# A change to a kernel

A Trainium2 kernel in raw Bass. Each change is traced through the code before it is run; then its result is given, and at the end why.

## The inputs

From the reference program:

~~~python
kernel_name = 'mk_xattn_ffn_d1_seqx_r2_6a9774'
~~~

The reference program's inputs, by name, type and shape:

~~~text
x: float32 [8, 512, 2048]
ctx_4096: float32 [8, 512, 2048]
L0_ffn_gate: float32 [8, 16]
L0_ffn_kernel: float32 [2048, 2048]
L0_ffn_bias: float32 [2048]
L0_ffn_lora_A: float32 [16, 32, 2048]
L0_ffn_lora_B: float32 [16, 2048, 32]
L0_ffn_lora_A_shared: float32 [32, 2048]
L0_ffn_lora_B_shared: float32 [2048, 32]
~~~

## The kernel

This version passes the check below. Parts that the changes do not touch are left out, as marked.

~~~python
from contextlib import ExitStack
import concourse.bass as bass
import numpy as np
from concourse import mybir
FP32 = mybir.dt.float32
FP16 = mybir.dt.float16
F32R = mybir.dt.float32r
U32 = mybir.dt.uint32
ALU = mybir.AluOpType
ACT = mybir.ActivationFunctionType
AXX = mybir.AxisListType.X
P = 128
B, L, D = 8, 512, 2048
TT = L // P
GC = 512
GPB = D // GC
NG = B * GPB
CT = GC // P
HALF = L // 2
TOPK = int(2 * np.log(L))
NT = B * TT
# ... lines 22 to 54 left out
def ahead(b, g, k):
    c = (g + k) // GPB
    return (b + c if c else b), (g + k) % GPB
def piece(b, g, h):
    return 2 * GPB * b + 2 * g + h - GPB * B
def later(b, i):
    return not (isinstance(b, int) and b == 0 and i == 0)
def build(nc, x, ctx, gate, w, bias, lora_ab, lora_as, lora_bsT, fwd_tab, inv_tab, eye, nyq_mask, fwd_pair, out):
    x2 = nc.dram_tensor("x2_scratch", [B, L, D + 1024], FP32).ap()[:, :, 0:D]
# ... lines 64 to 70 left out
    with ExitStack() as outer:
        def sb(name, shape, dt=FP32, where=outer):
            return where.enter_context(nc.sbuf_tensor(name, shape, dt))
        def sem(name, where=outer):
            return where.enter_context(nc.semaphore(name))
# ... lines 76 to 143 left out
        with ExitStack() as st:
# ... lines 145 to 161 left out
            eo = sb("eo", [P, CT, L], FP32, st)
            cr = sb("cr", [P, CT, L], FP32, st)
            wd = sb("wd", [P, CT, L], FP32, st)
            wt = sb("wt", [P, 2, CT, 4, P], FP16, st)
            m16 = sb("m16", [P, CT, 16], FP32, st)
            m12 = sb("m12", [P, CT, TOPK], FP32, st)
            nmax = sb("nmax", [P, CT], FP32, st)
            zsum = sb("zsum", [P, CT], FP32, st)
            rz = sb("rz", [P, CT], FP32, st)
            nyq = sb("nyq", [P, 1], FP32, st)
            wsum = sb("wsum", [P, KT], FP32, st)
            wtop = sb("wtop", [P, 4], FP32, st)
            rsum = sb("rsum", [P, TT], FP32, st)
            nm1 = sb("nm1", [P, TT], FP32, st)
            ssq = sb("ssq", [P, TT], FP32, st)
            eps1 = sb("eps1", [P, 1], FP32, st)
            ve1 = sb("ve1", [P, TT], FP32, st)
            bn1 = sb("bn1", [P, 2 * TT, TT * 6], FP32, st)
            mv1 = sb("mv1", [P, 2 * TT, 2], FP32, st)
            var_eps = sb("var_eps", [P, 2 * TT], FP32, st)
            negmean = sb("negmean", [P, 2 * TT], FP32, st)
            gsc = sb("gsc", [P, 1], FP32, st)
            wc = sb("wc", [P, D // 2], FP32, st)
            wch = sb("wch", [P, D // 2], FP16, st)
            ql = [xg[:, k, 2:4, :].rearrange("p t c -> p (t c)").bitcast(FP16).rearrange("p (t c) -> p t c", c=GC) for k in range(2)]
            w16 = [mi[:, 2 * k:2 * k + 2, :].rearrange("p a c -> p (a c)").bitcast(FP16).rearrange("p (j c) -> p j c", c=L) for k in range(2)]
            wcl = wc[:, :].bitcast(FP16)[:, 0:D // 2]
            ab_sum = ft[:, :, :, :].rearrange("p k s f -> p (k s f)")
            x_first = [mr[:, :, :].rearrange("p a c -> p (a c)"), mi[:, :, :].rearrange("p a c -> p (a c)"),
                       op[:, 0, :, :].rearrange("p a c -> p (a c)"), op[:, 1, :, :].rearrange("p a c -> p (a c)")]
            x_second = [a[:, :, :].rearrange("p a c -> p (a c)") for a in (wd, xv)] + [
                        spe[:, 1, :, :, :].rearrange("p a b c -> p (a b c)")[:, 0:D], spo[:, 1, :, :, :].rearrange("p a b c -> p (a b c)")]
            s_xs = [[sem(f"s_xs{i}{k}", st) for k in range(TT)] for i in range(2)]
            s_gate = sem("s_gate", st)
            gate_ok = sem("gate_ok", st)
            half_ok = sem("half_ok", st)
            var_ok = sem("var_ok", st)
            first_ok = sem("first_ok", st)
            top_spec = sem("top_spec", st)
            row_max = sem("row_max", st)
            top_read = sem("top_read", st)
            s_xr = sem("s_xr", st)
            s_xrow = sem("s_xrow", st)
            s_wc = sem("s_wc", st)
            tab_hi = sem("tab_hi", st)
            tab_lo = sem("tab_lo", st)
            q_norm = sem("q_norm", st)
            cols_ok = sem("cols_ok", st)
            u_sub = sem("u_sub", st)
            u_hi = sem("u_hi", st)
            u_lo = sem("u_lo", st)
            q_fold = sem("q_fold", st)
            q_hi = sem("q_hi", st)
            q_lo = sem("q_lo", st)
            q_spec = sem("q_spec", st)
            c_spec = sem("c_spec", st)
            a_spec = sem("a_spec", st)
            c_out = sem("c_out", st)
            v_out = sem("v_out", st)
            row_sum = sem("row_sum", st)
            row_mean = sem("row_mean", st)
            eps_ok = sem("eps_ok", st)
            cprod = sem("cprod", st)
            cp_sum = sem("cp_sum", st)
            cp_turn = sem("cp_turn", st)
            corr_spec = sem("corr_spec", st)
            corr_out = sem("corr_out", st)
            own = sem("own", st)
            max_ok = sem("max_ok", st)
            nmax_ok = sem("nmax_ok", st)
            top12_ok = sem("top12_ok", st)
            z_ok = sem("z_ok", st)
            rz_ok = sem("rz_ok", st)
            exp_ok = sem("exp_ok", st)
            w_scaled = sem("w_scaled", st)
            w_ready = sem("w_ready", st)
            s_wt = [[sem(f"s_wt{a}{k}", st) for k in range(2)] for a in range(2)]
            wt_hi = sem("wt_hi", st)
            wt_lo = sem("wt_lo", st)
            w_spec = sem("w_spec", st)
            oprod = sem("oprod", st)
            pair_sum = sem("pair_sum", st)
            op_sum = sem("op_sum", st)
            hi_sum = sem("hi_sum", st)
            out_spec = sem("out_spec", st)
            out_add = sem("out_add", st)
            row_used = sem("row_used", st)
            ve_ok = sem("ve_ok", st)
            rsn_ok = sem("rsn_ok", st)
            s_wx = sem("s_wx", st)
            wx_used = sem("wx_used", st)
            top_ok = sem("top_ok", st)
            topall_ok = sem("topall_ok", st)
            scale_ok = sem("scale_ok", st)
            wch_ok = sem("wch_ok", st)
            wcl_ok = sem("wcl_ok", st)
            with nc.Block() as block:
                @block.sync
                def _(sp):
                    def load_row(b, g):
                        if later(b, g):
                            sp.wait_ge(u_sub, 2 * (GPB * b + g))
                        load_v_row(sp, b, g)
                    def load_query(b, g):
                        sp.wait_ge(q_spec, 4 * (GPB * b + g) - 4)
                        load_x(sp, b, g)
                    def load_context(b, g):
                        sp.wait_ge(a_spec, 4 * (GPB * b + g) - 4)
                        load_ctx(sp, b, g)
                    def load_residual(b, g):
                        sp.dma_start(xv[:, :, :], x_g[b, :, :, g * GC:(g + 1) * GC]).then_inc(s_xr, 16)
                    def load_adapter(b, g):
                        n = GPB * b + g
                        if later(b, g):
                            sp.wait_ge(gate_ok, n)
                        sp.dma_start(wc[:, :], lora_ab[n]).then_inc(s_gate, 16)
                        sp.dma_start(gsc[:, :], gate[0, bass.ds(n, 1)].partition_broadcast(P)).then_inc(s_gate, 16)
                    def load_weights(b, g, h):
                        half_w, k = divmod(piece(b, g, h), KT)
                        sp.dma_start(wc[:, :], w_t[k, :, half_w * (D // 2):(half_w + 1) * (D // 2)]).then_inc(s_wc, 16)
                    def store_weights(b, g, h):
                        m = piece(b, g, h)
                        sp.wait_ge(wch_ok, m + 1)
                        sp.wait_ge(wcl_ok, m + 1)
                        half_w, k = divmod(m, KT)
                        half_cols = slice(half_w * (D // 2), (half_w + 1) * (D // 2))
                        sp.dma_start(w_pair[0, k, :, half_cols], wch[:, :]).then_inc(s_wst, 16)
                        sp.dma_start(w_pair[1, k, :, half_cols], wcl).then_inc(s_wst, 16)
                    def turn_weights(b, g):
# ... lines 291 to 301 stand in the diff
                        sp.wait_ge(row_used, NG - 2 * GPB)
                        sp.dma_start(xt[:, 0, :], x2_g[0, :, 0, :]).then_inc(s_xt[0], 16)
                        sp.dma_start(vl[:, :], ctx[0, L - 1, :].partition_broadcast(P)).then_inc(s_vl, 16)
                        sp.dma_start(xt[:, 1, :], x2_g[0, :, 1, :]).then_inc(s_xt[1], 16)
                    def first_chunk_of_w():
                        for part in range(2):
                            ks = slice(part * KT // 2, (part + 1) * KT // 2)
                            for a, dst in enumerate(("w_hi0", "w_lo0")):
                                sp.dma_start(early[dst][:, ks, :], w_pair[a, ks, :, 0:512].rearrange("k p o -> p k o")).then_inc(s_w[part], 16)
                    def step(b, g, more, lead, far, last, rows, convert):
                        n = GPB * b + g
                        if far:
                            load_row(*ahead(b, g, 3))
                            load_query(*ahead(b, g, 3))
                        if convert:
                            store_weights(b, g, 0)
                        if not convert:
                            sp.wait_ge(row_used, n + 1)
                            sp.dma_start(xrow[:, :], w_t[n]).then_inc(s_wx, 16)
                            load_adapter(b, g)
                        elif rows:
                            sp.wait_ge(row_used, n + 1)
                            nb, nt = ahead(b, g, 1)
                            sp.dma_start(xrow[:, :], x_g[nb + 2, :, nt, :]).then_inc(s_xrow, 16)
                        if convert:
                            sp.wait_ge(s_wst, 32 * piece(b, g, 0) + 32)
                            load_weights(b, g, 1)
                            if last and g == GPB - 2:
                                first_rows_of_x2()
                        if not last:
                            load_context(*ahead(b, g, 4))
                        if convert:
                            store_weights(b, g, 1)
                        if lead:
                            turn_weights(*ahead(b, g, 1))
                        if not convert:
                            sp.wait_ge(wx_used, n + 1)
                            nb, nt = ahead(b, g, 1)
                            sp.dma_start(xrow[:, :], x_g[nb + 2, :, nt, :]).then_inc(s_xrow, 16)
                        if convert:
                            if lead:
                                sp.wait_ge(s_wst, 32 * piece(b, g, 1) + 32)
                                load_weights(*ahead(b, g, 1), 0)
                                if last and g == GPB - 2:
                                    first_chunk_of_w()
                        sp.wait_ge(out_add, 4 * n + 4)
                        sp.dma_start(x2_g[b, :, :, g * GC:(g + 1) * GC], xv[:, :, :]).then_inc(s_st, 16)
                        if lead:
                            sp.wait_ge(s_st, 16 * n + 16)
                            load_residual(*ahead(b, g, 1))
                    sp.dma_start(ft[:, :, :, :], fwd_tab).then_inc(s_ft, 16)
                    sp.dma_start(nyq[:, :], nyq_mask).then_inc(s_ft, 16)
                    load_v_row(sp, 0, 0)
                    load_ctx(sp, 0, 0)
                    for t in range(TT):
                        sp.dma_start(x_first[t], x_g[0, :, t, :]).then_inc(s_xs[0][t], 16)
                    sp.dma_start(fp[:, :, :, :, :], fwd_pair).then_inc(s_tabs, 16)
                    load_row(0, 1)
                    load_ctx(sp, 0, 1)
                    sp.dma_start(it[:, :, :], inv_tab).then_inc(s_tabs, 16)
                    sp.dma_start(ident[:, :], eye).then_inc(s_tabs, 16)
                    for t in range(TT):
                        sp.dma_start(x_second[t], x_g[1, :, t, :]).then_inc(s_xs[1][t], 16)
                    sp.dma_start(xrow[:, :], x_g[2, :, 0, :]).then_inc(s_xrow, 16)
                    sp.wait_ge(a_spec, 4)
                    load_ctx(sp, 0, 2)
                    sp.wait_ge(q_spec, 4)
                    load_x(sp, 0, 2)
                    load_row(0, 2)
                    load_context(0, 3)
                    turn_weights(0, 0)
                    sp.wait_ge(var_ok, 2)
                    load_residual(0, 0)
                    for g in range(GPB):
                        step(0, g, True, True, True, False, True, False)
                    for b in range(1, B // 2):
# ... lines 378 to 381 left out
                    load_weights(B // 2, 0, 0)
                    for g in range(GPB):
                        step(B // 2, g, True, True, True, False, True, True)
                    for g in range(GPB):
                        step(B - 3, g, True, True, True, False, g < GPB - 1, True)
                    for g in range(GPB):
                        step(B - 2, g, True, True, True, False, False, True)
                    for g in range(GPB):
                        step(B - 1, g, g + 2 < GPB, g + 1 < GPB, g + 3 < GPB, True, False, True)
                @block.gpsimd
                def _(pool):
# ... lines 393 to 399 left out
                    def rest_of_u(b, g):
                        m, k = GPB * b + g, g % 2
                        for i, h in enumerate((1, 0)):
# ... lines 403 to 412 left out
                    def rest_of_q(b, g):
                        m, k = GPB * b + g, g % 2
                        pool.wait_ge(q_fold, 2 * m + 2)
                        for h, src in enumerate((qa[:, :, :], xg[:, k, 0:2, :])):
# ... lines 417 to 425 left out
                    def out_sums(b, g):
# ... lines 427 to 429 left out
                        for h, (re, im) in enumerate(((mr, mi), (wd, mr))):
# ... lines 431 to 467 left out
                    def step(b, g, more, lead, far, rows):
                        if more:
                            fold_q(*ahead(b, g, 2))
                        if lead:
                            corr_sums(*ahead(b, g, 1))
                        out_sums(b, g)
                        if far:
                            subtract_row(*ahead(b, g, 3))
                        if rows and g == GPB - 1:
                            next_rows(b)
                        if more:
                            rest_of_q(*ahead(b, g, 2))
                        if far:
                            rest_of_u(*ahead(b, g, 3))
# ... lines 482 to 497 left out
                    with pool.Fori(1, B // 2) as b:
                        for g in range(GPB):
                            step(b, g, True, True, True, True)
                    with pool.Fori(B // 2, B - 2) as b:
                        for g in range(GPB):
                            step(b, g, True, True, True, True)
                    for g in range(GPB):
                        step(B - 2, g, True, True, True, False)
                    for g in range(GPB):
                        if g == GPB - 1:
                            first_of_x2()
                        step(B - 1, g, g + 2 < GPB, g + 1 < GPB, g + 3 < GPB, False)
                @block.scalar
                def _(act):
# ... lines 512 to 525 left out
                            act.wait_ge(s_x[k], 16 * (2 * b + g // 2))
                        for t in range(TT):
                            if first:
                                act.wait_ge(s_xs[0][t], 16)
                            src = x_first[t][:, g * GC:(g + 1) * GC] if first else xg[:, k, t, :]
                            nc.scalar.activation(xg[:, k, t, :], src, ACT.Identity,
                                                 bias=nbb[:, t:t + 1], scale=rsb[:, t:t + 1]).then_inc(q_norm, 1)
                    def high_of_q(b, g):
                        m, k = GPB * b + g, g % 2
                        if later(b, g):
                            act.wait_ge(q_spec, 4 * m)
                        for h, src in enumerate((qa[:, :, :], xg[:, k, 0:2, :])):
                            act.wait_ge(q_fold, 2 * m + h + 1)
                            nc.scalar.activation(qh[:, 2 * h:2 * h + 2, :], src, ACT.Copy).then_inc(q_hi, 1)
                    def high_of_u(b, g, parts=(0, 1)):
                        m, k = GPB * b + g, g % 2
                        if later(b, g):
                            act.wait_ge(a_spec, 4 * m)
                        for i, h in enumerate((1, 0)):
                            if i not in parts:
                                continue
                            act.wait_ge(u_sub, 2 * m + i + 1)
                            nc.scalar.activation(uh[:, 2 * h:2 * h + 2, :], cg[:, k, 2 * h:2 * h + 2, :], ACT.Copy).then_inc(u_hi, 1)
                    def turn_row(b, g):
                        m = GPB * b + g
                        act.wait_ge(cp_sum, 2 * m + 2)
                        nc.scalar.activation(cp[0:1, EI, :], cp[0:1, EI, :], ACT.Copy, scale=-1.0).then_inc(cp_turn, 1)
                    def store_spectrum(b, g, which):
                        m, k = GPB * b + g, g % 2
                        spec, kept = ((a_spec, v_out), (c_spec, c_out))[which]
                        even, odd = TURN[0], TURN[2]
                        if later(b, g) and later(b, g - 1):
                            act.wait_ge(oprod, 8 * m - 12)
                        act.wait_ge(spec, 4 * m + 1)
                        nc.scalar.activation(spe[:, k, which, 0::2, :], ps[:, even, :].unsqueeze(1).broadcast_to([P, 2, GC]),
                                             ACT.Copy).then_inc(kept, 1)
                        act.wait_ge(spec, 4 * m + 2)
                        nc.scalar.activation(spe[:, k, which, 1, :], ps[:, even + 1, :], ACT.Copy, scale=nyq[:, 0:1]).then_inc(kept, 1)
                        act.wait_ge(kept, 4 * m + 1)
                        nc.scalar.activation(spe[0:1, k, which, 2, :], ps[0:1, even + 1, :], ACT.Copy).then_inc(kept, 1)
                        if later(b, g) and later(b, g - 1):
                            act.wait_ge(oprod, 8 * m - 8)
                        act.wait_ge(spec, 4 * m + 4)
                        nc.scalar.activation(spo[:, k, which, :, :], ps[:, odd:odd + 2, :], ACT.Copy, scale=(-1.0, 1.0)[which]).then_inc(kept, 1)
                    def corr_to_sbuf(b, g):
                        m = GPB * b + g
                        if later(b, g):
                            act.wait_ge(w_ready, 4 * m)
                        for j in range(CT):
                            act.wait_ge(corr_spec, 4 * m + j + 1)
                            nc.scalar.activation(eo[:, j, :], ps[:, TURN[j], :], ACT.Copy).then_inc(corr_out, 1)
                    def exponentials(b, g):
                        m = GPB * b + g
                        act.wait_ge(max_ok, m + 1)
                        nc.scalar.activation(nmax[:, :], m16[:, :, 0], ACT.Copy, scale=-1.0 / (QSCALE * TSCALE)).then_inc(nmax_ok, 1)
                        act.wait_ge(nmax_ok, m + 1)
                        for j in range(CT):
                            nc.scalar.activation(ps[:, j, :], cr[:, j, :], ACT.Exp, bias=nmax[:, j:j + 1],
                                                 scale=1.0 / (QSCALE * TSCALE)).then_inc(exp_ok, 1)
                    def sums_of_top(b, g):
                        m = GPB * b + g
                        act.wait_ge(top12_ok, m + 1)
                        for j in range(CT):
                            nc.scalar.activation(m12[:, j, :], m16[:, j, 0:TOPK], ACT.Exp, bias=nmax[:, j:j + 1],
                                                 scale=1.0 / (QSCALE * TSCALE), accum_out=zsum[:, j:j + 1]).then_inc(z_ok, 1)
                    def divide_w(b, g):
                        m = GPB * b + g
                        act.wait_ge(rz_ok, m + 1)
                        for j in range(CT):
                            act.wait_ge(exp_ok, 4 * m + j + 1)
                            nc.scalar.activation(ps[:, j, :], ps[:, j, :], ACT.Copy, scale=rz[:, j:j + 1]).then_inc(w_scaled, 1)
                    def high_of_w(b, g):
                        n = GPB * b + g
# ... lines 599 to 604 stand in the diff
                            act.wait_ge(s_wst, 32 * m)
                        else:
                            act.wait_ge(scale_ok, 1)
                        act.wait_ge(s_wc, 16 * m + 16)
                        nc.scalar.activation(wch[:, :], wc[:, :], ACT.Copy, scale=w_scale[:, 0:1]).then_inc(wch_ok, 1)
                    def sum_of_weights(b, g):
                        n = GPB * b + g
                        act.wait_ge(s_wx, 16 * n + 16)
                        nc.scalar.activation(xrow[:, :], xrow[:, :], ACT.Abs, accum_out=wsum[:, bass.ds(n, 1)]).then_inc(wx_used, 1)
                    def row_statistics(b, g):
                        n = GPB * b + g
                        if g == 0 and later(b, g):
                            act.wait_ge(rsn_ok, 2 * b)
                        act.wait_ge(s_xrow, 16 * n + 16)
                        nc.scalar.activation(xrow[:, :], xrow[:, :], ACT.Copy, accum_out=rsum[:, g:g + 1]).then_inc(row_sum, 1)
                        act.wait_ge(row_sum, n + 1)
                        nc.scalar.activation(nm1[:, g:g + 1], rsum[:, g:g + 1], ACT.Copy, scale=-1.0 / D).then_inc(row_mean, 1)
                        act.wait_ge(row_mean, n + 1)
                        nc.scalar.activation(xrow[:, :], xrow[:, :], ACT.Square, bias=nm1[:, g:g + 1], accum_out=ssq[:, g:g + 1]).then_inc(row_used, 1)
                        if g == GPB - 1:
                            act.wait_ge(row_used, n + 1)
                            nc.scalar.activation(ve1[:, :], ssq[:, :], ACT.Identity, bias=eps1[:, 0:1], scale=QSCALE ** -2 / D).then_inc(ve_ok, 1)
                    def step(b, g, more, lead, far, rows, convert, first=False):
                        if convert and not first:
                            weights_high(b, g, 0)
                        if more:
                            high_of_q(*ahead(b, g, 2))
                        if rows and not first:
                            row_statistics(b, g)
                        if lead:
                            turn_row(*ahead(b, g, 1))
                        if first:
                            weights_high(b, g, 0)
                            row_statistics(b, g)
                        if far:
                            normalise(*ahead(b, g, 3))
                        if lead:
                            corr_to_sbuf(*ahead(b, g, 1))
                        if more:
                            store_spectrum(*ahead(b, g, 2), 1)
                            store_spectrum(*ahead(b, g, 2), 0)
                        if convert:
                            weights_high(b, g, 1)
                        if lead:
                            exponentials(*ahead(b, g, 1))
                        if far:
                            high_of_u(*ahead(b, g, 3), (0,))
                        if lead:
# ... lines 653 to 658 stand in the diff
                            sum_of_weights(b, g)
                    act.wait_ge(s_ft, 32)
                    nc.scalar.activation(fth[:, :, :, :], ft[:, :, :, :], ACT.Copy).then_inc(tab_hi, 1)
                    nc.scalar.activation(fnh[:, :, :, :], ft[:, :, OR:OI + 1, :], ACT.Copy, scale=-1.0).then_inc(tab_hi, 1)
                    act.wait_ge(tab_lo, 1)
                    nc.scalar.activation(fnl[:, :, :, :], ftl[:, :, OR:OI + 1, :], ACT.Copy, scale=-1.0).then_inc(tab_hi, 1)
                    high_of_u(0, 0)
                    store_spectrum(0, 0, 1)
                    normalise(0, 0)
                    high_of_q(0, 0)
                    store_spectrum(0, 0, 0)
                    normalise(0, 1)
                    high_of_u(0, 1)
                    turn_row(0, 0)
                    high_of_q(0, 1)
                    corr_to_sbuf(0, 0)
                    act.wait_ge(var_ok, 2)
                    store_spectrum(0, 1, 1)
                    store_spectrum(0, 1, 0)
                    exponentials(0, 0)
# ... lines 679 to 690 stand in the diff
                        step(B // 2, g, True, True, True, True, True, g == 0)
                    for g in range(GPB):
                        step(B - 3, g, True, True, True, True, True)
                    for g in range(GPB):
                        step(B - 2, g, True, True, True, False, True)
                    for g in range(GPB):
                        step(B - 1, g, g + 2 < GPB, g + 1 < GPB, g + 3 < GPB, False, True)
                    act.wait_ge(vl_ok, 1)
                    act.wait_ge(nb_ok, 1)
                    nc.scalar.activation(h[:, :], xt[:, 0, :], ACT.Identity, bias=nb2[:, 0:1], scale=rs2[:, 0:1]).then_inc(h_ok, 1)
                    act.wait_ge(h_ok, 1)
                    act.wait_ge(corr_spec, 4 * NG)
                    for q in range(2):
                        if q:
                            act.wait_ge(s_hh, 16)
                        nc.scalar.activation(h16[:, :], h[:, q * D // 2:(q + 1) * D // 2], ACT.Copy).then_inc(hi_ok, 1)
                        act.wait_ge(hi_ok, q + 1)
                        act.dma_start_transpose(early["h_hi0"][:, q * KT // 2:(q + 1) * KT // 2, :], h16[:, :]).then_inc(s_hh, 16)
                        act.wait_ge(lo_ok, q + 1)
                        act.dma_start_transpose(early["h_lo0"][:, q * KT // 2:(q + 1) * KT // 2, :], h_rest[q]).then_inc(s_hl[q], 16)
                @block.tensor
                def _(pe):
                    def forward_u(kind, k, part, fresh):
                        for r in range(2):
                            row = 2 * part + r
                            if fresh or kind < OR:
                                high, rest = fth[:, r, kind, :], ftl[:, r, kind, :]
                            else:
                                high, rest = fnh[:, r, kind - OR, :], fnl[:, r, kind - OR, :]
                            for i, (tab, val) in enumerate(((high, uh[:, row, :]), (rest, uh[:, row, :]), (high, cgl[:, k, row, :]))):
                                last = nc.tensor.matmul(ps[:, TURN[kind], :], tab, val, start=(fresh and r == 0 and i == 0),
                                                        stop=(r == 1 and i == 2), skip_group_check=not fresh)
                        return last
                    def forward_pair(bank, kind, pair, part):
                        for k in range(2):
                            for i, (tab, val) in enumerate(((0, 0), (1, 0), (0, 1))):
                                last = nc.tensor.matmul(ps[:, bank, :], fp[:, tab, k, kind, :], pair[val][:, 2 * part + k, :],
                                                        start=(k == 0 and i == 0), stop=(k == 1 and i == 2))
                        return last
                    def c_spectrum(b, g):
                        m, k = GPB * b + g, g % 2
                        pe.wait_ge(u_lo, 2 * m + 1)
                        for i in range(4):
                            if later(b, g):
                                pe.wait_ge(corr_out, 4 * m - 3 + i)
                            forward_u(i, k, 1, True).then_inc(c_spec, 1)
                    def v_spectrum(b, g):
                        m, k = GPB * b + g, g % 2
                        pe.wait_ge(u_lo, 2 * m + 2)
                        for i in range(4):
                            pe.wait_ge(c_out, 4 * m + (1, 3, 4, 4)[i])
                            forward_u(i, k, 0, False).then_inc(a_spec, 1)
                    def q_spectrum(b, g):
                        m, k = GPB * b + g, g % 2
                        pe.wait_ge(q_lo, 2 * m + 2)
                        if later(b, g) and not later(b, g - 1):
                            pe.wait_ge(cprod, 4)
                        for i in range(4):
                            if later(b, g) and later(b, g - 1):
                                pe.wait_ge(out_add, 4 * m - 7 + i)
                            forward_pair(4 + i, i, (qh, ql[k]), i // 2).then_inc(q_spec, 1)
                    def forward_w(bank, kind, part):
                        dst = ps[:, bank, :].rearrange("p (j c) -> p j c", c=P)
                        for k in range(2):
                            for i, (tab, val) in enumerate(((0, 0), (1, 0), (0, 1))):
                                last = nc.tensor.matmul(dst, fp[:, tab, k, kind, :], wt[:, val, :, 2 * part + k, :],
                                                        start=(k == 0 and i == 0), stop=(k == 1 and i == 2))
                        return last
                    def top_to_row():
                        pe.wait_ge(top_ok, 1)
                        nc.tensor.transpose(ps[0:1, 3, 0:P], wtop[:, 0:1], ident[:, :]).then_inc(top_spec, 1)
                    def top_to_all():
                        pe.wait_ge(row_max, 1)
                        nc.tensor.matmul(ps[:, 3, P:P + 1], ones[0:1, :], wtop[0:1, 1:2], start=True, stop=True).then_inc(topall_ok, 1)
                    def weight_spectra(b, g, lead, scale):
                        n = GPB * b + g
                        pe.wait_ge(wt_lo, 4 * n + 4)
                        for a in range(2):
                            for k in range(2):
                                pe.wait_ge(s_wt[a][k], 16 * n + 16)
                        if scale:
                            top_to_row()
                        for i in range(4):
                            if scale and i == 1:
                                top_to_all()
                            if scale and i == 3:
                                pe.wait_ge(top_read, 1)
                            forward_w(i, (ER, EI)[i % 2], i // 2).then_inc(w_spec, 1)
                        if lead:
                            pe.wait_ge(cprod, 4 * n + 8)
                        else:
                            pe.wait_ge(out_add, 4 * n)
                        for i in range(4):
                            forward_w(4 + i, (OR, OI)[i % 2], i // 2).then_inc(w_spec, 1)
                    def correlation(b, g):
                        m = GPB * b + g
                        pe.wait_ge(cp_turn, m + 1)
                        if not later(b, g):
                            pe.wait_ge(v_out, 4)
                        for j in range(CT):
                            if later(b, g):
                                pe.wait_ge(oprod, 8 * m - (6 if j < 2 else 4))
                            for h in range(2):
                                for i in range(2):
                                    s = 2 * h + i
                                    last = nc.tensor.matmul(ps[:, TURN[j], h * HALF:(h + 1) * HALF], cp[:, s, j * P:(j + 1) * P],
                                                            it[:, s, :], start=(i == 0), stop=(i == 1))
                            last.then_inc(corr_spec, 1)
                    def output(b, g):
                        n = GPB * b + g
                        pe.wait_ge(hi_sum, 2 * n + 2)
                        for t in TURN:
                            pe.wait_ge(op_sum, 6 * n + (4 if t > 1 else 6))
                            for s in range(4):
                                last = nc.tensor.matmul(ps[:, 4 + TURN[t], :], it[:, s, (t % 2) * P:(t % 2 + 1) * P], op[:, t // 2, s, :],
                                                        start=(s == 0), stop=(s == 3))
                            last.then_inc(out_spec, 1)
                    def step(b, g, more, lead, scale=False):
                        if lead:
                            q_spectrum(*ahead(b, g, 1))
                        weight_spectra(b, g, lead, scale)
                        if lead:
                            correlation(*ahead(b, g, 1))
                        if more:
                            c_spectrum(*ahead(b, g, 2))
                            v_spectrum(*ahead(b, g, 2))
                        output(b, g)
                    pe.wait_ge(tab_hi, 3)
                    pe.wait_ge(tab_lo, 1)
                    c_spectrum(0, 0)
                    v_spectrum(0, 0)
                    pe.wait_ge(s_tabs, 48)
                    q_spectrum(0, 0)
                    correlation(0, 0)
                    c_spectrum(0, 1)
                    v_spectrum(0, 1)
                    for g in range(GPB):
                        step(0, g, True, True)
                    pe.wait_ge(eps_ok, 2)
                    for b in range(1, B // 2):
                        for g in range(GPB):
                            step(b, g, True, True)
                    for g in range(GPB):
                        step(B // 2, g, True, True, g == 0)
                    for b in range(B // 2 + 1, B - 1):
                        for g in range(GPB):
                            step(b, g, True, True)
                    for g in range(GPB):
                        step(B - 1, g, g + 2 < GPB, g + 1 < GPB)
                @block.vector
                def _(dve):
                    def corr_products(b, g):
                        m, k = GPB * b + g, g % 2
                        dve.wait_ge(v_out, 4 * m + 4)
                        dve.wait_ge(q_spec, 4 * m + 2)
                        nc.vector.tensor_tensor(eo[:, 0:2, :], ps[:, 4:6, :], spe[:, k, 0, 0:2, :], ALU.mult).then_inc(cprod, 1)
                        if later(b, g):
# ... lines 848 to 898 left out
                    def w_rest(b, g):
                        n = GPB * b + g
                        for j in range(CT):
                            dve.wait_ge(wt_hi, 4 * n + j + 1)
                            nc.vector.scalar_tensor_tensor(out=w16[1][:, j, :], in0=ps[:, j, :], scalar=WSCALE, in1=w16[0][:, j, :],
                                                           op0=ALU.mult, op1=ALU.subtract).then_inc(wt_lo, 1)
                    def products_even(b, g):
                        n, k = GPB * b + g, g % 2
                        split = "p (a r) c -> p a r c"
                        both = ps[:, 0:4, :].rearrange(split, a=2)
# ... lines 909 to 911 left out
                        dve.wait_ge(w_spec, 8 * n + 4)
                        nc.vector.tensor_tensor(mr[:, :, :].rearrange(split, a=2), both, spe[:, k, :, 0:2, :], ALU.mult).then_inc(oprod, 1)
                        nc.vector.tensor_tensor(mi[:, :, :].rearrange(split, a=2), both, spe[:, k, :, 1:3, :], ALU.mult).then_inc(oprod, 1)
                        nc.vector.tensor_tensor(mhr[:, :, :], ps[:, 0:2, :], spe[:, k, 1, 0:2, :], ALU.mult).then_inc(oprod, 1)
                        nc.vector.tensor_tensor(mhi[:, :, :], ps[:, 0:2, :], spe[:, k, 1, 1:3, :], ALU.mult).then_inc(oprod, 1)
                    def products_odd(b, g, lead):
                        n, k = GPB * b + g, g % 2
                        split = "p (a r) c -> p a r c"
                        both = ps[:, 4:8, :].rearrange(split, a=2)
                        dve.wait_ge(w_spec, 8 * n + 8)
                        nc.vector.tensor_tensor(wd[:, :, :].rearrange(split, a=2), both, spo[:, k, :, :, :], ALU.mult).then_inc(oprod, 1)
# ... lines 923 to 926 left out
                        nc.vector.tensor_tensor(mr[:, :, :].rearrange(split, a=2), both, spo[:, k, :, ::-1, :], ALU.mult).then_inc(oprod, 1)
# ... lines 928 to 934 left out
                    def top_lags(b, g, convert, adapter=None, output=None):
# ... lines 936 to 948 left out
                        for i, j in enumerate((1, 2, 3, 0)):
# ... lines 950 to 971 left out
                    def add_output(b, g, banks):
                        n = GPB * b + g
                        dve.wait_ge(s_xr, 16 * n + 16)
                        for i, t in enumerate(TURN):
# ... lines 976 to 999 left out
                    def step(b, g, lead, convert, first=False, last_sum=False):
                        if not convert and later(b, g):
                            add_adapter(*ahead(b, g, -1))
                        if first:
                            largest_of_row()
                        if lead:
                            corr_products(*ahead(b, g, 1))
# ... lines 1007 to 1016 left out
                        if lead:
                            top_lags(*ahead(b, g, 1), (b, g) if convert else None, (b, g) if last_sum else None, (b, g))
                            w_rest(*ahead(b, g, 1))
# ... lines 1020 to 1031 left out
                    for part, src in enumerate((qa[:, :, :], xg[:, 0, 0:2, :])):
# ... lines 1033 to 1043 left out
                    with dve.Fori(1, B // 2 - 1) as b:
                        for g in range(GPB):
                            step(b, g, True, False)
                    for g in range(GPB):
                        step(B // 2 - 1, g, True, False, False, g == GPB - 1)
                    largest_of_rows()
                    for g in range(GPB):
                        step(B // 2, g, True, True, g == 0)
                    with dve.Fori(B // 2 + 1, B - 1) as b:
                        for g in range(GPB):
                            step(b, g, True, True)
                    for g in range(GPB):
                        step(B - 1, g, g + 1 < GPB, True)
        mid.close()
        with ExitStack() as st:
# ... lines 1059 to 1110 left out
            with nc.Block() as block:
                out_t = out.rearrange("b (t p) c -> b p t c", p=P)
                @block.sync
                def _(sp):
# ... lines 1115 to 1139 left out
                    def load_w(c, part):
                        ks = slice(part * KT // 2, (part + 1) * KT // 2)
                        cols = slice(c * 512, (c + 1) * 512)
                        for a, dst in enumerate((w_hi[c], w_lo[c])):
# ... lines 1144 to 1159 left out
                    def step(b, t, more, gated):
# ... lines 1161 to 1172 left out
                        if more:
                            sp.wait_ge(s_out[t % 2], 16 * (2 * b + t // 2 + 1))
                            load(*ahead(b, t, 2))
                            if t == TT - 2 and not (isinstance(b, int) and b == B - 1):
# ... lines 1177 to 1180 left out
                    with sp.Fori(1, B - 1) as b:
                        for t in range(TT):
                            step(b, t, True, True)
                    for t in range(TT):
                        step(B - 1, t, t + 2 < TT, False)
# ... lines 1186 to 1188 left out
                def _(pool):
# ... lines 1190 to 1207 left out
                    with pool.Fori(1, B) as b:
# ... lines 1209 to 1212 left out
                def _(act):
# ... lines 1214 to 1250 left out
                    def step(b, t, more):
                        high_of_ax(b, t)
                        if more:
                            normalise(*ahead(b, t, 1))
                            if t == TT - 1:
                                high_of_ab(b + 1)
                            high_of_h(*ahead(b, t, 1))
# ... lines 1258 to 1262 left out
                    for b in range(1, B - 1):
                        for t in range(TT):
                            step(b, t, True)
                    for t in range(TT):
                        step(B - 1, t, t + 1 < TT)
                @block.tensor
                def _(pe):
# ... lines 1270 to 1324 left out
                    def step(b, t, more, gated):
# ... lines 1326 to 1331 left out
                        if more:
                            adapter_in(*ahead(b, t, 1))
# ... lines 1334 to 1339 left out
                    for b in range(1, B - 1):
                        for t in range(TT):
                            step(b, t, True, True)
                    for t in range(TT):
                        step(B - 1, t, t + 1 < TT, False)
                @block.vector
                def _(dve):
# ... lines 1347 to 1440 left out
                    def step(b, t, more, gated):
                        n, nxt = TT * b + t, ahead(b, t, 1)
# ... lines 1443 to 1482 left out
                    with dve.Fori(1, B - 1) as b:
                        for t in range(TT):
                            step(b, t, True, True)
                    for t in range(TT):
                        step(B - 1, t, t + 1 < TT, False)
def kernel(x, ctx_4096, L0_ffn_gate, L0_ffn_kernel, L0_ffn_bias, L0_ffn_lora_A, L0_ffn_lora_B,
# ... lines 1489 to 1513 left out
    args.append(nc.dram_tensor("out", (B, L, D), FP32, kind="ExternalOutput").ap())
# ... lines 1515 to 1517 left out
~~~

## The check

Each version is built for the chip and then run in the instruction-level simulator with its race detector on. The run must end, and the outputs must be finite and agree with the reference within bounds. A version can fail by a data race, a semaphore race, a deadlock, NaN or inf, wrong values, a read of memory that it has not written, or a refusal by the build. The simulator fills memory that was never written with NaN and refuses most reads of bytes that still belong to an earlier tile.

## Change 1, to the kernel above

~~~diff
--- before.py
+++ after.py
@@ -291,11 +291,10 @@
                         n = GPB * b + g
                         if later(b, g):
                             sp.wait_ge(w_spec, 8 * n)
-                        for a, split in enumerate((wt_hi, wt_lo)):
-                            for k in range(2):
-                                sp.wait_ge(split, 4 * n + 2 * k + 2)
-                                sp.dma_start_transpose(wt[:, a, 2 * k:2 * k + 2, :, :].rearrange("p j l c -> p (j l) c"),
-                                                       w16[a][:, 2 * k:2 * k + 2, :].rearrange("p j l -> p (j l)")).then_inc(s_wt[a][k], 16)
+                        for k in range(2):
+                            sp.wait_ge(wt_lo, 4 * n + 2 * k + 2)
+                            sp.dma_start_transpose(wt[:, 1, 2 * k:2 * k + 2, :, :].rearrange("p j l c -> p (j l) c"),
+                                                   w16[1][:, 2 * k:2 * k + 2, :].rearrange("p j l -> p (j l)")).then_inc(s_wt[1][k], 16)
                     def first_rows_of_x2():
                         sp.wait_ge(q_spec, 4 * NG)
                         sp.wait_ge(a_spec, 4 * NG)
@@ -599,6 +598,14 @@
                         for j in range(CT):
                             act.wait_ge(w_ready, 4 * n + j + 1)
                             nc.scalar.activation(w16[0][:, j, :], ps[:, j, :], ACT.Copy, scale=WSCALE).then_inc(wt_hi, 1)
+                    def turn_high(b, g):
+                        n = GPB * b + g
+                        if later(b, g):
+                            act.wait_ge(w_spec, 8 * n)
+                        for k in range(2):
+                            act.wait_ge(wt_hi, 4 * n + 2 * k + 2)
+                            act.dma_start_transpose(wt[:, 0, 2 * k:2 * k + 2, :, :].rearrange("p j l c -> p (j l) c"),
+                                                    w16[0][:, 2 * k:2 * k + 2, :].rearrange("p j l -> p (j l)")).then_inc(s_wt[0][k], 16)
                     def weights_high(b, g, h):
                         m = piece(b, g, h)
                         if not (isinstance(m, int) and m == 0):
@@ -653,6 +660,7 @@
                             sums_of_top(*ahead(b, g, 1))
                             divide_w(*ahead(b, g, 1))
                             high_of_w(*ahead(b, g, 1))
+                            turn_high(*ahead(b, g, 1))
                         if far:
                             high_of_u(*ahead(b, g, 3), (1,))
                         if not convert:
@@ -679,12 +687,13 @@
                     sums_of_top(0, 0)
                     divide_w(0, 0)
                     high_of_w(0, 0)
+                    turn_high(0, 0)
                     high_of_u(0, 2)
                     normalise(0, 2)
                     act.wait_ge(eps_ok, 2)
                     for g in range(GPB):
                         step(0, g, True, True, True, True, False)
-                    with act.Fori(1, B // 2) as b:
+                    for b in range(1, B // 2):
                         for g in range(GPB):
                             step(b, g, True, True, True, True, False)
                     for g in range(GPB):
~~~

### Trace

1. The diff, hunk by hunk.
- Hunk 1: SP `turn_weights` drops the `a = 0` transposes. It keeps `w16[1]` to `wt[:, 1]`, the waits on `w_spec` and `wt_lo`, and the increments of `s_wt[1][k]`.
- Hunk 2: new ACT function `turn_high`. It waits on `w_spec` and `wt_hi`, transposes `w16[0]` to `wt[:, 0]`, and increments `s_wt[0][k]`.
- Hunk 3: `turn_high(*ahead(b, g, 1))` follows `high_of_w` in the ACT `step`.
- Hunk 4: `turn_high(0, 0)` joins the ACT prologue, and `act.Fori(1, B // 2)` becomes a Python `range`.

2. Numbers. GPB = 2048 / 512 = 4, NG = 32, CT = 4. `n` runs 0 to 31. `wt` is `[128, 2, 4, 4, 128]` FP16. Each transpose moves a source of 2 × 512 = 1024 FP16 columns into `[128, 8, 128]`.

3. Legality. The Trainium skill, "DMA: Bandwidth & Descriptors", allows a plain DMA transpose from SP or ACT, with a 2-byte dtype and an SBUF destination. The operands are those of the removed `a = 0` lines, and the ACT tail already holds `act.dma_start_transpose`. With the loop unrolled, `b` is an int in every ACT step, so `n` and all wait values are static. `later(b, g)` is false only for (0, 0), and `ahead(0, g, 1)` never yields (0, 0). No buffer or semaphore is added.

4. Is `w16[0]` written before ACT reads it? `high_of_w` increments `wt_hi` once per `j`, reaching 4n+j+1. For n = 0, k = 0 waits for 2 (j = 0, 1) and k = 1 waits for 4. For n = 17 the values are 70 and 72, for n = 31 they are 126 and 128. The increment hangs on the activation itself, so the same-engine wait is a completion wait. `act.wait_ge(wt_hi, 4 * n + 2 * k + 2)` closes it.

5. Can the new `wt[:, 0]` overwrite what PE still reads? `weight_spectra(n-1)` adds 8 to `w_spec`, reaching 8n. `act.wait_ge(w_spec, 8 * n)` stands before both transposes: 8 for n = 1, 136 for n = 17, 248 for n = 31. PE reads only after `pe.wait_ge(s_wt[a][k], 16 * n + 16)`. Each `s_wt[0][k]` gets 16 per group: the prologue for n = 0, then `lead` steps for n = 1 to 31. The transpose for n+1 waits for `w_spec` ≥ 8n+8, which follows PE's wait for n, so each semaphore has one DMA in flight.

6. Can the `w_spec` wait block ACT for ever? In ACT step n-1, `corr_to_sbuf(n)` precedes `turn_high(n)` and waits for `corr_spec` ≥ 4n+j+1. PE's step n-1 runs `weight_spectra(n-1)` before `correlation(n)`. So all eight groups of `forward_w` were issued before the matmuls ACT has already waited on, and they need nothing ACT issues later. For n = 0 there is no such wait. No cycle arises.

7. Later overwrite of the source. `w16[0]` aliases `mi[:, 0:2]`. `products_even` writes `mi` after `dve.wait_ge(w_spec, 8 * n + 4)`, which follows PE's waits on all four `s_wt` at 16n+16. `high_of_w(n+1)` follows `corr_spec` of n+1, which follows `weight_spectra(n)` on PE. The reads of the ACT transposes are complete in both cases. Pool's use of `mi` in `out_sums` is left out.

8. Waits removed from SP. `turn_weights` loses `wt_hi` ≥ 4n+2 and 4n+4. It ends on `wt_lo` ≥ 4n+4, and `w_rest` increments `wt_lo` only after `dve.wait_ge(wt_hi, 4 * n + j + 1)`. Everything after `turn_weights` on SP therefore still stands behind `wt_hi` ≥ 4n+4. DVE and the ACT DMA both only read `w16[0]`.

9. Two transposing streams. Before the change all four transposes of a group came from SP, one stream. Now two come from ACT and two from SP. What orders them?
- n = 0, ACT: wait `wt_hi` ≥ 2, transpose k = 0; wait `wt_hi` ≥ 4, transpose k = 1. Both are issued just after the four activations finish.
- n = 0, DVE: `w_rest` handles j = 0, 1 after `wt_hi` ≥ 1, 2 and raises `wt_lo` to 2.
- n = 0, SP: `sp.wait_ge(wt_lo, 2)`, then transpose into `wt[:, 1, 0:2]`.
- SP's waits in `turn_weights` are `w_spec` ≥ 8n and `wt_lo`. `w_spec` ≥ 8n implies only `s_wt[0][k]` ≥ 16n, the previous group. `wt_lo` comes from DVE, which depends on `wt_hi`, raised before ACT's transposes start. The only printed wait on `s_wt[0][k]` is PE's, and it also waits for SP's transposes.
- ACT's `turn_high` has no wait on `s_wt[1][k]`.
- n = 17: SP passes `w_spec` ≥ 136 and `wt_lo` ≥ 70 while `s_wt[0][0]` may still be at 272, short of 288. n = 31: `wt_lo` ≥ 126 passes with `s_wt[0][0]` short of 512.

No line orders the two streams within a group, and both are released by the same `wt_hi` counts a few instructions apart.

10. What the unordered pair means. The same DMA page states that the transposes issued from SP and those issued from ACT are separate streams, that in flight together they can silently corrupt both destinations, and that the later stream must wait for the earlier one's full completion count. The addresses `wt[:, 0]` and `wt[:, 1]` are disjoint, so the conflict lies in the shared crossbar rather than in common bytes. It is still a pair of unordered accesses that damages both outputs, present in each of the 32 groups. At which stage the tools report it, build or race detector, the Trainium skill does not say.

11. The ACT tail. Its transposes into `early["h_hi0"]` come after ACT's last step and keep their place. The last `turn_high` (n = 31) runs on the same stream as them. Their relation to SP's last `turn_weights` is not altered: those lines and waits are untouched by the diff.

12. Weighing. Counts, producer waits and overwrite waits all close in steps 4 to 8, and no deadlock appears. The one open fault is step 9: ACT's and SP's transposes are unordered from group 0 onward, on every schedule, since no wait links them. The forecast is a race report on the concurrent transposes. A refusal at build is second. A pass is third, and would need the check to look only at overlapping bytes, which are all ordered here.

Verdict before the run: it fails with a data race (chance of passing: 30 in 100).

### Result

The version failed with a data race.

~~~text
RaceCondition: Serialization hazard (transpose DMA then transpose DMA): the earlier instruction completes at semaphore $183 >= 16 and engine SP has only waited for $183 >= 0 when the current instruction issues; two descriptor streams (different issuing engines or SWDGE queues) may have crossbar transposes in flight at the same time. On trn2 both complete with status ok while whole source rows can land in the wrong columns of both destinations. Make that engine wait for the value the earlier instruction completes at, its full completion count: a smaller count, or waiting only until the earlier instruction has issued, is not enough.
Earlier instruction:
I-2200 : ACT DmaTransposeAnt wait:S[wt_hi]>=2 out=[dt.float16@wt_set:[[4096, 128], [128, 8], [1, 128]]] in=[dt.float16@mi_set:[[4096, 128], [1, 1024]]] tile_src_rows=16 tile_src_cols=128  update:S[s_wt00]+=16
Current instruction:
I-90 :  SP DmaTransposeAnt wait:S[wt_lo]>=2 out=[dt.float16@wt_set+2048:[[4096, 128], [128, 8], [1, 128]]] in=[dt.float16@mi_set+2048:[[4096, 128], [1, 1024]]] tile_src_rows=16 tile_src_cols=128  update:S[s_wt10]+=16
~~~

## Trying a fix

Step 9 found this. I-2200 is ACT's k = 0 transpose for n = 0, completing at `s_wt00` ($183) = 16; I-90 is SP's, held only by `wt_lo` >= 2. SP needs both `s_wt[0][k]` at 16n+16 before its first transpose of every group.

~~~diff
--- before.py
+++ after.py
@@ -292,4 +292,6 @@
                         if later(b, g):
                             sp.wait_ge(w_spec, 8 * n)
+                        for k in range(2):
+                            sp.wait_ge(s_wt[0][k], 16 * n + 16)
                         for k in range(2):
                             sp.wait_ge(wt_lo, 4 * n + 2 * k + 2)
~~~

SP now issues after both ACT transposes of group n have landed. The reverse edge holds: ACT's `w_spec` >= 8n follows PE's waits on both `s_wt[1][k]` at 16n. `turn_high` directly follows `high_of_w`, on which `wt_lo` already depended, so no new deadlock cycle is expected. The remaining risks are a checker that ignores the indirect edge through PE and left-out uses of `mi`; both look small. Chance of passing: 86 in 100.

The patched version passed the check.

The run confirms that SP's waits on both `s_wt[0][k]` at 16n+16, with the existing path back through PE and `w_spec`, satisfy the check; the patched version was not run on a chip. The patch cures the fault and keeps the split between the engines. It gives up any overlap of ACT's and SP's transposes within a group: SP's first one now also waits for ACT's k = 1.

## Why change 1 failed

The rule comes from the message and from the Trainium skill, "DMA: Bandwidth & Descriptors": transposes issued from SP and from ACT are separate streams, and the later stream must wait for the earlier one's full completion count. Before the change SP issued all four transposes of a group, a single stream, and that protected them. A chip can be harmed: the skill page reports silent corruption of both destinations on trn2.

The trace in hindsight. Step 9 decided it, and step 10 supplied the rule. One clause of step 9 is false: "Both are issued just after the four activations finish" is assured only for k = 1. The k = 0 transpose waits for `wt_hi` ≥ 2 alone, so only two activations need have finished. This does not alter the fault. Step 10's "damages both outputs" is too strong: the page says that transposes in flight together can corrupt them. The result settles the doubt of steps 10 and 12: the build accepted the kernel, and the race detector reports unordered transposes on disjoint bytes.

Step 7 left Pool's use of `mi` to left-out lines, and the patched version's pass shows no fault there. Step 11 is wrong that "those lines and waits are untouched by the diff": hunk 1 rewrites `turn_weights`, though it keeps the `w_spec` and `wt_lo` waits. Nor does the step name the wait that orders ACT's tail transposes after SP's last ones; the check reported nothing there once the patch was in. Step 9's "a few instructions apart" was a guess at timing.

To carry over. When a change adds a `dma_start_transpose` or moves it to another issuing engine, list every transpose of any other stream that can be in flight with it: those from SP, those from ACT, and the gathers with transpose from each GpSimd queue. Check, in both directions, that the later stream waits for the earlier one's full completion count, directly or through another engine, even where sources and destinations are disjoint.
